# A change to a kernel

A Trainium2 kernel in Tile. Each change is traced through the code before it is run; then its result is given, and at the end why.

## The inputs

From the reference program:

~~~python
kernel_name = 'mk_perceiver_d1_seqx_r2_65d88d'
~~~

The reference program's inputs, by name, type and shape:

~~~text
x: float32 [1, 512, 512]
ctx_1024: float32 [1, 8192, 512]
L0_xattn_Wq: float32 [512, 1024]
L0_xattn_bq: float32 [1024]
L0_xattn_Wk: float32 [512, 1024]
L0_xattn_bk: float32 [1024]
L0_xattn_Wv: float32 [512, 1024]
L0_xattn_bv: float32 [1024]
L0_xattn_Wo: float32 [1024, 512]
L0_xattn_bo: float32 [512]
L0_attn_norm1_w: float32 [512]
L0_attn_norm2_w: float32 [512]
L0_attn_in_proj_w: float32 [2048, 512]
L0_attn_conv_w: float32 [1024, 1, 4]
L0_attn_conv_b: float32 [1024]
L0_attn_x_proj_w: float32 [64, 1024]
L0_attn_dt_proj_w: float32 [1024, 32]
L0_attn_dt_proj_b: float32 [1024]
L0_attn_A_log: float32 [1024, 16]
L0_attn_D: float32 [1024]
L0_attn_out_proj_w: float32 [512, 1024]
L0_attn_w1: float32 [2048, 512]
L0_attn_w3: float32 [2048, 512]
L0_attn_w2: float32 [512, 2048]
L0_ffn_router_w: float32 [16, 512]
L0_ffn_gate_up_w: float32 [16, 512, 1024]
L0_ffn_down_w: float32 [16, 512, 512]
L0_ffn_shared_gate_w: float32 [1024, 512]
L0_ffn_shared_up_w: float32 [1024, 512]
L0_ffn_shared_down_w: float32 [512, 1024]
~~~

## The kernel

This version passes the check below. Parts that the changes do not touch are left out, as marked.

~~~python
from contextlib import ExitStack
import concourse.bass as bass
import concourse.tile as tile
from concourse import mybir
from concourse.masks import make_identity
from concourse._compat import with_exitstack
F16 = mybir.dt.float16
F32 = mybir.dt.float32
U16 = mybir.dt.uint16
AF = mybir.ActivationFunctionType
ALU = mybir.AluOpType
AX = mybir.AxisListType
PSUM = bass.MemoryType.PSUM
DRAM = bass.MemoryType.DRAM
P = 128
NQ = 512
DM = 512
NC4 = DM // P
NPAIR = 8
CH = 512
NCH = 8192 // CH
NT = CH // P
WS = 16.0
WF = 64.0
PSHIFT = 6.93
NOV, MOV = 7, 2
VW = 130
NPASS = NPAIR // 2
NDC = NCH // 2
HQ = NQ // 2
NSTEP = 32
PASSN = 16 * (4 * 2592 + 8 * 406) + 2 * 2592 + 600
LAST = 8000
XR = 2 * DM + 4
PACE = (1.3, 1.6)
NWE = 20
@with_exitstack
def perceiver_layer(ctx: ExitStack, tc: tile.TileContext, a: dict, out: bass.AP):
    nc = tc.nc
    const = ctx.enter_context(tc.tile_pool(name="const", bufs=1))
    scr = ctx.enter_context(tc.tile_pool(name="scr", bufs=1, space=DRAM))
    ident = const.tile([P, P], F32, name="ident")
    make_identity(nc, ident)
    x_sb = const.tile([P, 4, DM], F32, name="x_sb")
    oT = const.tile([P, 2, NPAIR, NQ], F16, name="oT", tag="big16")
    oTh, oTl = oT[:, 0], oT[:, 1]
    ctx_d = [scr.tile([P, 2, 2, 2, CH], F16, name=f"ctx_d{c}") for c in range(NCH)]
    v_d = [
        [scr.tile([P, 2 * NT, 4, VW], F16, name=f"v_d{g}_{c}") for c in range(NDC)]
        for g in range(NPASS)
    ]
    k_d = [[scr.tile([P, 2, 2 * CH], F16, name=f"k_d{p}_{c}") for c in range(NDC)] for p in range(NPAIR)]
    mlp_d = {
        n: [scr.tile([P, 2, 1024], F16, name=f"{n}_d{i}") for i in range(k)]
        for n, k in (("inp", 8), ("outp", 4), ("w1", 8), ("w3", 8), ("w2", 8), ("rsg", 4), ("rsu", 4), ("rsd", 4), ("Wo", 4))
    }
    sum_d = scr.tile([NQ + P, DM], F32, name="sum_d")
    xd_d = scr.tile([(16 + NOV) * P, XR], U16, name="xd_d")
    def norm_stats(pool, src, tag):
        st = pool.tile([P, 4, 6], F32, name=f"st_{tag}", tag="st")
        mv = pool.tile([P, 4, 2], F32, name=f"mv_{tag}", tag="mv")
        for i in range(4):
            nc.vector.bn_stats(st[:, i, :], src[:, i, :])
            nc.vector.bn_aggr(mv[:, i, :], st[:, i, :])
        return mv
    def layernorm(pool, dst, src, tag, eps=1e-5):
        mv = norm_stats(pool, src, tag)
        rs = pool.tile([P, 4], F32, name=f"rs_{tag}", tag="rs")
        nc.vector.tensor_scalar(rs, mv[:, :, 1], eps, None, ALU.add)
        nc.scalar.activation(rs, rs, AF.Sqrt)
        nc.vector.reciprocal(rs, rs)
        for i in range(4):
            nc.vector.tensor_scalar(
                dst[:, i, :], src[:, i, :], mv[:, i, 0:1], rs[:, i : i + 1], ALU.subtract, ALU.mult
            )
    def rmsnorm(pool, dst, src, tag, eps=1e-6):
        mv = norm_stats(pool, src, tag)
        ms = pool.tile([P, 4], F32, name=f"ms_{tag}", tag="ms")
        nc.vector.tensor_mul(ms, mv[:, :, 0], mv[:, :, 0])
        nc.vector.tensor_add(ms, ms, mv[:, :, 1])
        nc.vector.tensor_scalar(ms, ms, eps, None, ALU.add)
        nc.scalar.activation(ms, ms, AF.Sqrt)
        nc.vector.reciprocal(ms, ms)
        for i in range(4):
            nc.vector.tensor_scalar(dst[:, i, :], src[:, i, :], ms[:, i : i + 1], None, ALU.mult)
    def transpose_split(src, hi, lo, scale=None, full=None):
        for d in range(NC4):
            pt = bank_j([P, NQ], F32, "pt_x")
            for i in range(4):
                nc.tensor.transpose(pt[:, i * P : (i + 1) * P], src[:, i, d * P : (d + 1) * P], ident)
            if scale is None:
                nc.scalar.copy(hi[:, d, :], pt)
                nc.vector.tensor_tensor(lo[:, d, :], pt, hi[:, d, :], ALU.subtract)
                if full is not None:
                    nc.scalar.copy(full[:, d, :], pt)
            else:
                sc = scale[:, d : d + 1]
                nc.scalar.activation(hi[:, d, :], pt, AF.Copy, scale=sc)
                nc.vector.scalar_tensor_tensor(lo[:, d, :], pt, sc, hi[:, d, :], ALU.mult, ALU.subtract)
    def split_dve(hi, lo, src):
        nc.vector.tensor_copy(hi, src)
        nc.vector.tensor_tensor(lo, src, hi, ALU.subtract)
    nc.scalar.preload_act_table_set("natural_log_exp_and_others")
    late, attn = ExitStack(), ExitStack()
    def R(es, name, bufs):
        return es.enter_context(tc.tile_pool(name=name, bufs=bufs, side="right", reuse_waits="tile"))
    ps_s = ctx.enter_context(tc.tile_pool(name="ps_s", bufs=2, space=PSUM))
    ps_o = ctx.enter_context(tc.tile_pool(name="ps_o", bufs=1, space=PSUM))
    ps_x = ctx.enter_context(tc.tile_pool(name="ps_x", bufs=2, space=PSUM))
    ps_j = ctx.enter_context(tc.tile_pool(name="ps_j", bufs=2, space=PSUM))
    jn = [0, True]
    def bank_j(shape, dtype, name):
        if jn[1]:
            jn[0] += 1
            if jn[0] % 3 == 0:
                return ps_o.tile(shape, dtype, name=name, tag="po1")
        return ps_j.tile(shape, dtype, name=name, tag="pj")
    L = R(late, "late", 1)
# ... lines 119 to 121 left out
    NB = 2
    btiles = []
    for i in range(NB):
        b = L.tile([P, 2, 2 * CH], F16, name=f"kb{i}")
# ... lines 126 to 128 left out
    NQT = 4
    qlms = []
    qhhs = [(L if i == (NPAIR - 1) % NQT else sb1).tile([P, 2, NQ], F16, name=f"qhh{i}") for i in range(NQT)]
    for i in range(NQT):
        t = (L if i == (NPAIR - 1) % NQT else sb1).tile([P, 2, NQ], F16, name=f"qlm{i}")
        nc.gpsimd.memset(t[64:128], 0.0)
        qlms.append(t)
    vss = [sb1.tile([P, 2, 4, VW], F16, name=f"vs{i}") for i in range(3)]
# ... lines 137 to 139 left out
    bq_sb = sb1.tile([P, NPAIR], F32, name="bq_sb")
    bk_sb = sb1.tile([P, NPAIR], F32, name="bk_sb")
    bv_sb = L.tile([P, NPAIR], F32, name="bv_sb")
# ... lines 143 to 146 left out
    def stage_w(src, n, tag, stage=("wst", 1), bufs=2):
        st = sb2.tile([P, NC4, n], F32, name=f"wst_{tag}", tag=stage[0], bufs=stage[1])
        nc.sync.dma_start(st, src)
        return lambda: split_w(st, n, tag, bufs)
    def split_w(st, n, tag, bufs):
        hi = sb2.tile([P, NC4, n], F16, name=f"wh_{tag}", tag=f"wh{tag}", bufs=bufs)
        lo = sb2.tile([P, NC4, n], F16, name=f"wl_{tag}", tag=f"wl{tag}", bufs=bufs)
        nc.scalar.activation(hi, st, AF.Copy, scale=WS)
        nc.vector.scalar_tensor_tensor(lo, st, WS, hi, ALU.mult, ALU.subtract)
        return hi, lo
    def load_w(*x, **k):
        return stage_w(*x, **k)()
    xTh = sb1.tile([P, NC4, NQ], F16, name="xTh")
    xTl = sb1.tile([P, NC4, NQ], F16, name="xTl")
    def first_norm():
        xn = sb2.tile([P, 4, DM], F32, name="xn", tag="runm0", bufs=1)
        layernorm(sb1, xn, x_sb, "ln0")
        transpose_split(xn, xTh, xTl)
        bo_bc = sb2.tile([P, DM], F32, name="bo_bc", tag="t2k", bufs=4)
        nc.sync.dma_start(bo_bc, a["bo"].to_broadcast((P, DM)))
        for i in range(4):
            nc.gpsimd.tensor_tensor(x_sb[:, i, :], x_sb[:, i, :], bo_bc, ALU.add)
    def mm3(ps, wh, wl, xh, xl, n, start=True, stop=True):
        for i in range(n):
            nc.tensor.matmul(ps, lhsT=wh(i), rhs=xh(i), start=start and i == 0, stop=False)
            nc.tensor.matmul(ps, lhsT=wh(i), rhs=xl(i), start=False, stop=False)
            nc.tensor.matmul(ps, lhsT=wl(i), rhs=xh(i), start=False, stop=stop and i == n - 1)
    state = [dict() for _ in range(NPAIR)]
    def qproj(p, w):
        wh, wl = w
        ps = bank_j([P, NQ], F32, f"psq{p}")
        mm3(ps, lambda i: wh[:, i, :], lambda i: wl[:, i, :], lambda i: xTh[:, i, :], lambda i: xTl[:, i, :], NC4)
        q32 = sb2.tile([P, NQ], F32, name="q32", tag="t2k", bufs=4)
        nc.scalar.activation(q32, ps, AF.Identity, bias=bq_sb[:, p : p + 1], scale=1.0 / WS)
        qh = sb2.tile([P, NQ], F16, name="qh", bufs=4)
        ql = sb2.tile([P, NQ], F16, name="ql", bufs=2)
        split_dve(qh, ql, q32)
        return qh, ql
    def qplace(p, qh, ql):
        qhh = qhhs[p % NQT]
        qlm = qlms[p % NQT]
        for hh in range(2):
            s = slice(hh * 64, hh * 64 + 64)
            nc.sync.dma_start(qhh[0:64, hh, :], qh[s])
            nc.sync.dma_start(qhh[64:128, hh, :], qh[s])
            nc.sync.dma_start(qlm[0:64, hh, :], ql[s])
        state[p]["q"] = qhh, qlm
    def ctx_first(c):
        t = []
        for j in (0, 2):
            u = sb3.tile([P, 2, 2, CH], F16, name="ctxc", tag="phl" if c % 2 else "ctxc", bufs=4)
            t.append(u)
            f = sb2.tile([P, 2, CH], F32, name="cf", tag="p32", bufs=3)
# ... lines 200 to 205 left out
            nc.sync.dma_start(ctx_d[c][:, j // 2], u)
        return t
    def ctx_load(c):
        t = []
        for j in range(2):
            u = sb3.tile([P, 2, 2, CH], F16, name="ctxc", tag="ctxc", bufs=4)
            nc.sync.dma_start(u, ctx_d[c][:, j])
            t.append(u)
        return t
    def kproj_units(p, c, ct, w, ks):
        wh, wl = w
# ... lines 217 to 223 left out
        hl = sb3.tile([P, 2, CH], F16, name="khl", bufs=4)
# ... lines 225 to 232 left out
    def vproj_units(g, c, ct, w, j):
# ... lines 234 to 237 left out
        for t in range(2):
            sl = slice((2 * j + t) * P, (2 * j + t + 1) * P)
            for i in range(NC4):
                nc.tensor.matmul(ps[:, t, :], lhsT=ct[i // 2][:, 0, i % 2, sl], rhs=wh[:, i, :], start=i == 0, stop=False)
                nc.tensor.matmul(ps[:, t, :], lhsT=ct[i // 2][:, 0, i % 2, sl], rhs=wl[:, i, :], start=False, stop=False)
                nc.tensor.matmul(ps[:, t, :], lhsT=ct[i // 2][:, 1, i % 2, sl], rhs=wh[:, i, :], start=False, stop=i == NC4 - 1)
                if i == 1 or (i == 3 and t == 0):
                    yield 648
        pv = ps.rearrange("p t (h d) -> p t h d", d=64)
# ... lines 247 to 251 left out
    def smax_units(c, i, qh, kh, runm, wide):
        if c == 0:
            runm[i] = sb2.tile([P, 4, 2, CH], F16, name=f"runm{i}", tag=f"runm{i}", bufs=1)
        for q2 in range(2):
            sf = sb3.tile([P, 2, 2, CH], F16, name="sf", bufs=2)
            pss = []
            for qi in range(2):
                qt = 2 * q2 + qi
                for hh in range(2):
                    s = slice(hh * 64, hh * 64 + 64)
                    pool, tag = (ps_s, "pss") if wide and qi else (ps_x, "px")
                    ps = pool.tile([P, CH], F32, name="psx", tag=tag)
# ... lines 264 to 278 left out
    def maxrow_units(p, i, runm):
        runm = runm[i]
        qlm = state[p]["q"][1]
        m = sb2.tile([P, 2, 4], F32, name="mx")
# ... lines 283 to 285 left out
        for _ in range(3):
# ... lines 287 to 289 left out
        r = sb2.tile([8, P], F16, name="mrow")
# ... lines 291 to 298 left out
    def main_load(p, c):
        b = btiles[bcount[0] % NB]
        bcount[0] += 1
        kd = k_d[p][c].rearrange("(h d) x n -> d x h n", h=2)
        k = L.tile([P, 2, 2 * CH], F16, name="k", bufs=2)
        nc.sync.dma_start(k[0:64], kd[:, 0])
        nc.sync.dma_start(k[64:128], kd[:, 1])
        nc.sync.dma_start(b[0:64], kd[:, 0])
        v = L.tile([P, 2 * NT, 2, VW], F16, name="v", bufs=3)
        nc.sync.dma_start(v, v_d[p // 2][c][:, :, 2 * (p % 2) : 2 * (p % 2) + 2])
        return k, b, v
    def scores(u, m, ld, sp, alone=False):
        p, h = u
# ... lines 312 to 315 left out
        for i in range(2):
# ... lines 317 to 319 left out
            ps = pool.tile([P, 2, HQ], F32, name="pss", tag=tag)
# ... lines 321 to 324 left out
        p32 = sp[0].tile([P, 2, 2, HQ], F32, name="p32", tag="p32", bufs=sp[2])
        phl = sp[1].tile([P, 2, 2, 2, HQ], F16, name="phl", tag="phl", bufs=4)
# ... lines 327 to 335 left out
        nc.vector.tensor_tensor(pl, p32, ph, ALU.subtract)
        return v, ph, pl
    def av(po, m, x):
        v, ph, pl = x
# ... lines 340 to 354 left out
    def unit_end(u, po, sp):
        p, h = u
        oq = sp.tile([P, 2, 2, 64], F32, name="oq", tag="oq", bufs=1)
        rl = sp.tile([P, 2, 2], F32, name="rl", tag="rl", bufs=1)
# ... lines 359 to 378 left out
    def filler():
        side = []
        def pump():
            while side:
                u = next(side[0], None)
                if u is not None:
                    yield u
                    break
                side.pop(0)
        def pass_weights(g):
            pr = (2 * g, 2 * g + 1)
            out = []
            for src, n, tag, bufs in (
                (a["Wk"][pr[0]], P, "k", 4), (a["Wk"][pr[1]], P, "k", 4), (a["Wv"][g], 256, "v", 2),
                (a["Wq"][pr[0]], P, "q", 2), (a["Wq"][pr[1]], P, "q", 2),
            ):
                w = stage_w(src, n, tag, bufs=bufs)
                yield None
                out.append(w())
            yield out[0:2], out[2], out[3:5]
        nw = None
        for g in range(NPASS):
# ... lines 401 to 414 left out
            for c in range(NCH):
                if c == NCH - 7 and g < NPASS - 1:
                    nws = pass_weights(g + 1)
                if c >= NCH - 7 and g < NPASS - 1:
                    nw = next(nws, None) or nw
                ct = nct
                nxt = g * NCH + c + 1
# ... lines 422 to 426 left out
                for n, gen in enumerate(gens):
                    for u in gen:
                        yield u
                        k += 1
                        if k % (2 if g else 4) == 0 or len(side) > 2:
                            yield from pump()
                if g == 0 and c == 0:
                    first_norm()
# ... lines 435 to 441 left out
            if g == NPASS - 1:
                while side:
                    yield from pump()
                    yield LAST / 10
            passes[0] = g + 1
    fill = filler()
    done = [0.0]
    def advance(ns):
        while done[0] < ns:
            u = next(fill, None)
            done[0] = 1e12 if u is None else done[0] + u
    PE = {mybir.EngineType.PE}
    ALL = PE | {mybir.EngineType.DVE, mybir.EngineType.Activation}
    def weight_prep():
        zero = sb2.tile([P, 2 * DM], F16, name="zero", tag="t2k", bufs=4)
        nc.gpsimd.memset(zero, 0.0)
        none = sb2.tile([P, 2, 1], mybir.dt.int32, name="none", bufs=1)
        nc.gpsimd.memset(none, 0)
        nc.gpsimd.iota(none[:, 0], pattern=[[0, 1]], base=NQ, channel_multiplier=1)
        for k in range(16 + NOV):
            rows = slice(k * P, (k + 1) * P)
            nc.sync.dma_start(xd_d[rows, 0 : 2 * DM], zero.bitcast(U16))
            nc.sync.dma_start(xd_d[rows, 2 * DM : XR], none.rearrange("p a o -> p (a o)").bitcast(U16))
            if k % 4 == 3 or k == 15 + NOV:
                yield
        nc.sync.dma_start(sum_d[NQ : NQ + P, :], zero.bitcast(F32))
        blocks = [(name, i, dst) for name in mlp_d for i, dst in enumerate(mlp_d[name])]
        def fetch(j):
            f = sb2.tile([P, 1024], F32, name="mpf", bufs=2)
            nc.sync.dma_start(f, a[blocks[j][0]][:, blocks[j][1]])
            return f
        nf = fetch(0)
        yield
        for j, (name, i, dst) in enumerate(blocks):
            f = nf
            if j + 1 < len(blocks):
                nf = fetch(j + 1)
            yield
            for h in range(2):
                sl = slice(h * 512, h * 512 + 512)
                hl = sb2.tile([P, 2, 512], F16, name="mph", tag="t2k", bufs=4)
# ... lines 483 to 489 left out
    NLAST = len(units) - 1
    LEAD = 27500
    loads = {}
    def load(j):
        if j < len(units) * NDC:
            loads[j] = main_load(units[j // NDC][0], j % NDC)
# ... lines 496 to 505 left out
    NFILL = 12 * NSTEP - 6
# ... lines 507 to 509 left out
    def drain():
        pu, pm, px = pend.pop(0)
        if pm == 0:
            po[:] = [ps_o.tile([P, 2, VW], F32, name=f"po{hh}", tag=f"po{hh}") for hh in range(2)]
        av(po, pm, px)
        if pm == NSTEP - 1:
            e = unit_end(pu, po, sp[0])
            next(e)
            enders.append(e)
    for n in range(NLAST * NSTEP):
# ... lines 520 to 526 left out
        if enders and m == 4:
            for _ in enders.pop(0):
                pass
        while len(pend) > (2 if m == 2 else 1):
            drain()
# ... lines 532 to 538 left out
    while enders:
        for _ in enders.pop(0):
            pass
    attn.close()
    ma.close()
# ... lines 544 to 558 left out
        for _ in range(2):
# ... lines 560 to 563 left out
    for _ in enders.pop(0):
        pass
    jn[1] = True
    while not ready:
        ready = next(tl)
    late.close()
    for _ in tl:
        pass
def tail(tc, a, out, const, scr, ident, x_sb, mlp_d, oT, sum_d, xd_d, psums):
    nc = tc.nc
    IW = 1.0 / WF
    H = 256
    I32 = mybir.dt.int32
    U32 = mybir.dt.uint32
    ps_s, ps_o, ps_x, bank_j = psums
# ... lines 579 to 581 left out
    def pool(st, name, side):
        return st.enter_context(tc.tile_pool(name=name, bufs=1, side=side, reuse_waits="tile"))
    T, F = pool(es, "T", "left"), pool(es, "F", "left")
    m1, m2 = pool(M, "m1", "left"), pool(M, "m2", "left")
    def acc(i):
        if i < 2:
            return ps_s.tile([P, DM], F32, name=f"acc{i}", tag="pss")
        nacc[0] += 1
        if nacc[0] % 3 == 0:
            return ps_o.tile([P, DM], F32, name="acc3", tag="po0")
        return ps_x.tile([P, DM], F32, name="acc4", tag="px")
    def lnexp():
        tc.keep_in_program_order(nc.scalar.preload_act_table_set("natural_log_exp_and_others"))
    def rsqrt(out_, t, n, tag):
        nc.scalar.activation(out_, t, AF.Ln)
        nc.scalar.activation(out_, out_, AF.Exp, scale=-0.5)
        w = T.tile([P, n], F32, name=f"nw_{tag}", tag=f"nwt{n}", bufs=2)
        nc.vector.tensor_mul(w, out_, out_)
        nc.vector.tensor_mul(w, w, t)
        nc.vector.tensor_scalar(w, w, -0.5, 1.5, ALU.mult, ALU.add)
        nc.vector.tensor_mul(out_, out_, w)
    def stats(src, n, tag):
        st = T.tile([P, n, 6], F32, name=f"st_{tag}", tag=f"st{n}", bufs=2)
        mv = T.tile([P, n, 2], F32, name=f"mv_{tag}", tag=f"mv{n}", bufs=2)
        for i in range(n):
            nc.vector.bn_stats(st[:, i, :], src[:, i, :])
            nc.vector.bn_aggr(mv[:, i, :], st[:, i, :])
        return mv
    def small(n, name):
        return T.tile([P, n], F32, name=name, tag=f"sm{n}", bufs=6)
    def transposeT(src, hi, lo, scale=None):
        for dd in (0, 2):
            pt = bank_j([P, 2, H], F32, "pt")
            for d in range(2):
                for i in range(2):
                    nc.tensor.transpose(
                        pt[:, d, i * P : (i + 1) * P], src[:, i, (dd + d) * P : (dd + d + 1) * P], ident
                    )
            if scale is None:
                nc.scalar.copy(hi[:, dd : dd + 2, :], pt)
                nc.vector.tensor_tensor(lo[:, dd : dd + 2, :], pt, hi[:, dd : dd + 2, :], ALU.subtract)
            else:
                for d in range(2):
                    sc = scale[:, dd + d : dd + d + 1]
                    nc.scalar.activation(hi[:, dd + d, :], pt[:, d], AF.Copy, scale=sc)
                    nc.vector.scalar_tensor_tensor(
                        lo[:, dd + d, :], pt[:, d], sc, hi[:, dd + d, :], ALU.mult, ALU.subtract
                    )
    def mm_block(ps, w, j, xh, xl, first=True):
        wr = w.rearrange("p x (b d m) -> p x b d m", b=2, d=NC4)
        for i in range(NC4):
            nc.tensor.matmul(ps, lhsT=wr[:, 0, j, i, :], rhs=xh[:, i, :], start=i == 0, stop=False)
            nc.tensor.matmul(ps, lhsT=wr[:, 0, j, i, :], rhs=xl[:, i, :], start=False, stop=False)
            nc.tensor.matmul(ps, lhsT=wr[:, 1, j, i, :], rhs=xh[:, i, :], start=False, stop=i == NC4 - 1)
    def mm_down(ps, xh, xl, w, j, start, stop):
        wh, wl = w[:, 0, j * 512 : j * 512 + 512], w[:, 1, j * 512 : j * 512 + 512]
        nc.tensor.matmul(ps, lhsT=xh, rhs=wh, start=start, stop=False)
        nc.tensor.matmul(ps, lhsT=xh, rhs=wl, start=False, stop=False)
        nc.tensor.matmul(ps, lhsT=xl, rhs=wh, start=False, stop=stop)
    nw = T.tile([P, 2, NC4], F32, name="nw")
    nc.sync.dma_start(nw[:, 0], a["nw1"])
    nc.sync.dma_start(nw[:, 1], a["nw2"])
    cw = m1.tile([P, 8, 4], F32, name="cw")
    cb = m1.tile([P, 8], F32, name="cb")
    Dv = m1.tile([P, 8], F32, name="Dv")
    Av = m1.tile([P, 8, 16], F32, name="Av")
# ... lines 648 to 651 left out
    one = m1.tile([P, 1], F32, name="one")
    nc.gpsimd.memset(one, 1.0)
    xpf = m2.tile([P, 8, 64], F32, name="xpf", tag="w2k", bufs=5)
    nc.sync.dma_start(xpf, a["xp"])
    xpw = m1.tile([P, 2, 8, 64], F16, name="xpw")
    nc.scalar.activation(xpw[:, 0], xpf, AF.Copy, scale=WF)
    nc.vector.scalar_tensor_tensor(xpw[:, 1], xpf, WF, xpw[:, 0], ALU.mult, ALU.subtract)
    dtw = m1.tile([P, 1024], F16, name="dtw")
    dtx = m1.tile([P, 2, H], F16, name="dtx")
# ... lines 661 to 663 left out
    for h in range(2):
        sl = slice(h * 512, h * 512 + 512)
        dtf = m2.tile([32, 512], F32, name="dtf", tag="w2k", bufs=5)
# ... lines 667 to 669 left out
        dbf = m2.tile([1, 512], F32, name="dbf", tag="w2k", bufs=5)
        nc.sync.dma_start(dbf, a["dtb"][:, sl])
        dbh = m2.tile([1, 2, 512], F16, name="dbh", tag="w2k", bufs=5)
# ... lines 673 to 677 left out
    u_sb = T.tile([P, 4, DM], F32, name="u_sb")
    xin = [m1.tile([P, 8, H], F32, name="xin0"), None]
    halo = m1.tile([P, 8, 3], F32, name="halo")
    nc.gpsimd.memset(halo, 0.0)
    carry = m1.tile([P, 8, 16], F32, name="carry")
    nc.gpsimd.memset(carry, 0.0)
    bc_d = [scr.tile([32, H], F32, name=f"bc_d{s}") for s in range(2)]
    def wload(n, i):
        w = F.tile([P, 2, 1024], F16, name="wpm", tag="wpm", bufs=5)
        nc.sync.dma_start(w, mlp_d[n][i])
        return w
    hT = [None, None]
    BC = [None, None]
    def prep(s):
# ... lines 692 to 710 left out
        h = F.tile([P, 2, DM], F32, name="h", tag="h", bufs=1)
# ... lines 712 to 719 left out
        hp = m2.tile([P, 2, NC4, H], F16, name="hT", bufs=2)
# ... lines 721 to 725 left out
        xs = m2.tile([P, 2, 8, H], F16, name="xs")
        xcs = []
        def silu_split(s, i, src):
            for j in range(2):
                e = 2 * i + j
                nc.scalar.activation(xin[s][:, e], src[:, j], AF.Silu, bias=cb[:, e : e + 1])
                nc.scalar.activation(xs[:, 0, e, :], src[:, j], AF.Silu, bias=cb[:, e : e + 1])
            es_ = slice(2 * i, 2 * i + 2)
            nc.vector.tensor_tensor(xs[:, 1, es_, :], xin[s][:, es_], xs[:, 0, es_, :], ALU.subtract)
        for i in range(4):
# ... lines 736 to 739 left out
            xp = m2.tile([P, 2, H + 3], F32, name="xp", bufs=2)
# ... lines 741 to 746 left out
            if s:
                dgs = []
                for j in range(2):
                    e = 2 * i + j
                    dg = m2.tile([P, 4, P], F32, name="dg", tag="w2k", bufs=5)
# ... lines 752 to 764 left out
            else:
                xc = m2.tile([P, 2, H], F32, name="xc", tag="w2k", bufs=5)
# ... lines 767 to 789 left out
        xd = m2.tile([64, H], F32, name="xd", tag="w2k", bufs=5)
# ... lines 791 to 799 left out
    def load_bc(s, k, pool_):
        bf = bc_d[s].rearrange("(o n) t -> o (n t)", o=1)
        for nq in range(4):
            x = pool_.tile([P, 4, H], F32, name=f"bc{k}{nq}")
            o = (k * 16 + nq * 4) * H
            nc.sync.dma_start(x.rearrange("p n t -> p (n t)"), bf[:, o : o + 4 * H].to_broadcast((P, 4 * H)))
            BC[s][k, nq] = x
    dlu = {}
    def delta(s, q):
# ... lines 809 to 812 left out
        w2 = lambda n: m2.tile([P, 2, H], F32, name=n, tag="w2k", bufs=5)
# ... lines 814 to 824 left out
        dl = m2.tile([P, 2, H], F32, name="dl", bufs=2)
        nc.vector.tensor_add(dl, rl, lg)
        du = m2.tile([P, 2, H], F32, name="du", bufs=2)
# ... lines 828 to 834 left out
        zs = m2.tile([P, 2, H], F32, name="zs", bufs=2)
# ... lines 836 to 839 left out
    def exps(g):
        s, b, nq = groups[g]
        dA = dAs[g % 3]
        for n in range(4):
            k = nq * 4 + n
            nc.scalar.activation(dA[:, n, 1:], dlu[s, b // 2][0][:, b % 2], AF.Exp, scale=Av[:, b, k : k + 1])
    def states(g):
        s, b, nq = groups[g]
        dA, hs = dAs[g % 3], hss[g % 3]
        du = dlu[s, b // 2][1]
        nc.vector.tensor_tensor(
            hs[:, :, 1:], BC[s][0, nq], du[:, b % 2].unsqueeze(1).to_broadcast((P, 4, H)), ALU.mult
        )
        hf = hs.rearrange("p n t -> p (n t)")
        nc.vector.tensor_tensor_scan(hf, dA.rearrange("p n t -> p (n t)"), hf, 0.0, ALU.mult, ALU.add)
    def carry_in(g):
        s, b, nq = groups[g]
        if s:
            nc.scalar.copy(hss[g % 3][:, :, 0], carry[:, b, nq * 4 : nq * 4 + 4])
    def carry_out(g):
        s, b, nq = groups[g]
        if not s:
            nc.scalar.copy(carry[:, b, nq * 4 : nq * 4 + 4], hss[g % 3][:, :, H])
    def outputs(g):
        s, b, nq = groups[g]
        hs = hss[g % 3]
        nc.vector.tensor_mul(hs[:, :, 1:], hs[:, :, 1:], BC[s][1, nq])
    pys = {}
    def sums(g):
        s, b, nq = groups[g]
        q, j = b // 2, b % 2
        if (s, q) not in pys:
            pys[s, q] = ps_s.tile([P, 2, H], F32, name="py", tag="pss")
        py, hs = pys[s, q], hss[g % 3]
        for n in range(4):
            nc.tensor.matmul(py[:, j, :], lhsT=ident, rhs=hs[:, n, 1:], start=nq + n == 0, stop=False)
        if nq == 3:
            nc.tensor.matmul(py[:, j, :], lhsT=dD[:, b], rhs=xin[s][:, b, :], start=False, stop=True)
    def gate(s, q, yT):
        zs = dlu.pop((s, q))[2]
        y = m2.tile([P, 2, H], F32, name="y", tag="w2k", bufs=5)
        nc.vector.tensor_mul(y, pys.pop((s, q)), zs)
        nc.scalar.copy(yT[:, 0, 2 * q : 2 * q + 2, :], y)
        yield
        nc.vector.tensor_tensor(yT[:, 1, 2 * q : 2 * q + 2, :], y, yT[:, 0, 2 * q : 2 * q + 2, :], ALU.subtract)
        yield
    def outproj(s, yT, h2):
        wout = [wload("outp", i) for i in range(4)]
        ts_ = slice(2 * s, 2 * s + 2)
        for i in range(2):
            px = bank_j([P, DM], F32, "px")
            for k in range(8):
                sl = slice(i * P, (i + 1) * P)
                mm_down(px, yT[:, 0, k, sl], yT[:, 1, k, sl], wout[k // 2], k % 2, k == 0, k == 7)
                if k % 4 == 3:
                    yield
            nc.vector.scalar_tensor_tensor(u_sb[:, 2 * s + i], px, IW, u_sb[:, 2 * s + i], ALU.mult, ALU.add)
        mv = stats(u_sb[:, ts_, :], 2, f"r2{s}")
        ms, rr = small(2, f"ms{s}"), small(2, f"rr{s}")
        nc.vector.tensor_mul(ms, mv[:, :, 0], mv[:, :, 0])
        nc.vector.tensor_add(ms, ms, mv[:, :, 1])
        nc.vector.tensor_scalar(ms, ms, 1e-6, None, ALU.add)
        yield
        rsqrt(rr, ms, 2, f"c{s}")
        yield
        h = F.tile([P, 2, DM], F32, name="h", tag="h", bufs=1)
        for i in range(2):
            nc.vector.tensor_scalar(h[:, i], u_sb[:, 2 * s + i], rr[:, i : i + 1], None, ALU.mult)
        nc.vector.tensor_add(x_sb[:, ts_, :], x_sb[:, ts_, :], u_sb[:, ts_, :])
        yield
        transposeT(h, h2[:, 0], h2[:, 1], scale=nw[:, 1])
        yield
    def ffn_ordered(s, h2, names, pm):
        nf = len(mlp_d[names[0]])
        def down(f2, gg, wd):
            for i in range(2):
                sl = slice(i * P, (i + 1) * P)
                for j in range(2):
                    k = 2 * f2 + j
                    mm_down(pm[i], gg[:, 0, j, sl], gg[:, 1, j, sl], wd, j, k == 0, k == 2 * nf - 1)
        prev = None
        for f2 in range(nf):
            wg, wu, wd = (wload(n, f2) for n in names)
            pg = bank_j([P, 2, H], F32, "pg")
            for j in range(2):
                mm_block(pg[:, j, :], wg, j, h2[:, 0], h2[:, 1])
            yield
            pu = bank_j([P, 2, H], F32, "pu")
            for j in range(2):
                mm_block(pu[:, j, :], wu, j, h2[:, 0], h2[:, 1])
            g = F2.tile([P, 2, H], F32, name="g32", bufs=2)
            nc.scalar.activation(g, pg, AF.Silu, scale=IW)
            yield
            if prev:
                down(*prev)
            nc.vector.scalar_tensor_tensor(g, pu, IW, g, ALU.mult, ALU.mult)
            gg = F2.tile([P, 2, 2, H], F16, name="gg", bufs=2)
            nc.scalar.copy(gg[:, 0], g)
            nc.vector.tensor_tensor(gg[:, 1], g, gg[:, 0], ALU.subtract)
            yield
            prev = f2, gg, wd
        down(*prev)
        yield
        for i in range(2):
            nc.vector.scalar_tensor_tensor(x_sb[:, 2 * s + i], pm[i], IW, x_sb[:, 2 * s + i], ALU.mult, ALU.add)
        yield
    rwf = T.tile([P, NC4, 16], F32, name="rwf")
    nc.sync.dma_start(rwf, a["rw"])
    rw = T.tile([P, 2, NC4, 16], F16, name="rw")
    nc.scalar.activation(rw[:, 0], rwf, AF.Copy, scale=WF)
    nc.vector.scalar_tensor_tensor(rw[:, 1], rwf, WF, rw[:, 0], ALU.mult, ALU.subtract)
    lg = T.tile([P, 4, 16], F32, name="lg")
    def ln2(s, xT):
        if callable(xT):
            xT = xT()
        ts_ = slice(2 * s, 2 * s + 2)
        mv = stats(x_sb[:, ts_, :], 2, f"l2{s}")
        v, r = small(2, f"lv{s}"), small(2, f"lr{s}")
        nc.vector.tensor_scalar(v, mv[:, :, 1], 1e-5, None, ALU.add)
        rsqrt(r, v, 2, f"d{s}")
        h = u_sb[:, ts_]
        for i in range(2):
            nc.vector.tensor_scalar(
                h[:, i], x_sb[:, 2 * s + i], mv[:, i, 0:1], r[:, i : i + 1], ALU.subtract, ALU.mult
            )
        yield xT
        transposeT(h, xT[:, 0], xT[:, 1])
        yield
        pl = bank_j([P, 2, 16], F32, "plg")
        for i in range(2):
            sl = slice(i * P, (i + 1) * P)
            n = 0
            for d in range(NC4):
                for x, y in ((0, 0), (0, 1), (1, 0)):
                    nc.tensor.matmul(
                        pl[:, i, :], lhsT=xT[:, x, d, sl], rhs=rw[:, y, d, :], start=n == 0, stop=n == 11
                    )
                    n += 1
        yield
        nc.scalar.activation(lg[:, ts_, :], pl, AF.Copy, scale=IW)
        yield
    MLP, RS = ("w1", "w3", "w2"), ("rsg", "rsu", "rsd")
    def h2tile():
        return F2.tile([P, 2, NC4, H], F16, name="h2", bufs=2)
    def wo_proj(s):
        w = [wload("Wo", i) for i in range(4)]
        for i in range(2 * s, 2 * s + 2):
            px = bank_j([P, DM], F32, "pwo")
            sl = slice(i * P, (i + 1) * P)
            for k in range(8):
                mm_down(px, oTh[:, k, sl], oTl[:, k, sl], w[k // 2], k % 2, k == 0, k == 7)
                if s and k % 4 == 3:
                    yield
            nc.vector.scalar_tensor_tensor(x_sb[:, i, :], px, IW, x_sb[:, i, :], ALU.mult, ALU.add)
            yield
    for _ in wo_proj(0):
        yield False
    for _ in prep(0):
        yield False
    for _ in delta(0, 0):
        pass
    yield True
    F2, m3 = pool(es, "F2", "right"), pool(M, "m3", "right")
    load_bc(0, 1, m3)
    dAs = [m3.tile([P, 4, H + 1], F32, name=f"dA{i}") for i in range(3)]
    hss = [m3.tile([P, 4, H + 1], F32, name=f"hs{i}") for i in range(3)]
    for t in dAs + hss:
        nc.gpsimd.memset(t[:, :, 0:1], 0.0)
    dD = m3.tile([P, 8, P], F32, name="dD")
    for e in range(8):
        nc.scalar.activation(dD[:, e], ident, AF.Copy, scale=Dv[:, e : e + 1])
    h2s = [h2tile() for _ in range(2)]
    mo = ExitStack()
    mo.enter_context(tc.manual_schedule(engines={mybir.EngineType.PE, mybir.EngineType.DVE, mybir.EngineType.Activation}))
    groups = [(s, b, nq) for s in range(2) for b in range(8) for nq in range(4)]
    seq = [(s, q) for s in range(2) for q in range(4)]
    yTs = [m3.tile([P, 2, 8, H], F16, name="yT", bufs=2)]
    def side0():
        yield from wo_proj(1)
        xin[1] = const.tile([P, 2, 8, H], F32, name="xin1", tag="big16")[:, 0]
        yield from prep(1)
    def side1():
        yield from outproj(0, yTs[0], h2s[0])
        yield from ffn_ordered(0, h2s[0], MLP, [acc(3), acc(3)])
        xT0 = h2tile()
        yield from ln2(0, xT0)
        yield from ffn_ordered(0, xT0, RS, [acc(3), acc(3)])
    sides = [side0(), side1()]
    due, given = 0.0, 0
    fixed = []
    exps(0)
    for g in range(64):
        s, b, nq = groups[g]
        i, r = g // 8, g % 8
        carry_in(g)
        if g:
            carry_out(g - 1)
        if g + 1 < 64:
            exps(g + 1)
        states(g)
        if g:
            outputs(g - 1)
        if g == 31:
            for _ in sides[0]:
                pass
            load_bc(1, 0, m1)
        if g == 32:
            load_bc(1, 1, m3)
        if g > 1:
            sums(g - 2)
        if r == 2 and i:
            gt_ = gate(*seq[i - 1], yTs[-1])
            next(gt_)
        if r == 3 and i:
            next(gt_)
            if seq[i] == (1, 0):
                yTs.append(m3.tile([P, 2, 8, H], F16, name="yT", bufs=2))
        if r == 3 and i < 7:
            if seq[i + 1] == (1, 0):
                for _ in sides[0]:
                    pass
            dl_ = delta(*seq[i + 1])
        if r in (3, 4, 5, 6) and i < 7:
            next(dl_)
        if s == 0 or g > 35:
            due += PACE[s]
            while given < due:
                given += 1
                next(sides[s], None)
    outputs(63)
    sums(62)
    sums(63)
    next(sides[1], None)
    gt_ = gate(1, 3, yTs[-1])
    next(gt_)
    next(sides[1], None)
    next(gt_)
    for n, _ in enumerate(outproj(1, yTs[-1], h2s[1])):
        if n >= 4:
            next(sides[1], None)
    M.close()
    G, g2 = pool(es, "G", "left"), pool(es, "g2", "left")
    def piece(k, t, i):
        sl = slice(i * 1024, i * 1024 + 1024)
        if k < 16:
            s = a[t][:, k, sl]
        else:
            s = a[t][:, bass.ds(regs[k - 16], 1), sl].rearrange("p o n -> p (o n)")
        f = g2.tile([P, 1024], F32, name="wef", bufs=6)
        nc.sync.dma_start(f, s)
        if t == "gu":
            w = g2.tile([P, 2, 1024], F16, name="we", bufs=NWE)
        else:
            w = F.tile([P, 2, 1024], F16, name="wpm", tag="wpm", bufs=5)
        nc.scalar.activation(w[:, 0], f, AF.Copy, scale=WF)
        nc.vector.scalar_tensor_tensor(w[:, 1], f, WF, w[:, 0], ALU.mult, ALU.subtract)
        W[k, t, i] = w
    W = {}
    lt = G.tile([P, P], F16, name="lt")
    ones = G.tile([P, P], F16, name="ones")
    nc.gpsimd.memset(ones, 1.0)
    nc.gpsimd.memset(lt, 1.0)
    nc.gpsimd.affine_select(
        out=lt, in_=lt, pattern=[[1, P]], compare_op=ALU.is_gt, fill=0.0, base=0, channel_multiplier=-1
    )
    id16 = G.tile([P, P], F16, name="id16")
    nc.vector.tensor_copy(id16, ident)
    io16 = G.tile([P, 16], F32, name="io16")
    nc.gpsimd.iota(io16, pattern=[[1, 16]], base=0, channel_multiplier=0, allow_small_or_imprecise_dtypes=True)
    one16 = G.tile([P, 16], F32, name="one16")
    nc.gpsimd.memset(one16, 1.0)
    oii = G.tile([P, NOV + 1], I32, name="oii")
    sent = []
    def route():
        xf = const.tile([P, 4, XR], U16, name="xf", tag="big16")
        xv = xf[:, :, 0 : 2 * DM].bitcast(F16)
        nc.scalar.copy(xv[:, :, 0:DM], u_sb)
        yield
        nc.vector.tensor_tensor(xv[:, :, DM : 2 * DM], u_sb, xv[:, :, 0:DM], ALU.subtract)
        nc.gpsimd.iota(xf[:, :, 2 * DM : 2 * DM + 2].bitcast(I32), pattern=[[1, 4], [0, 1]], base=0, channel_multiplier=4)
        mx = G.tile([P, 4, 8], F32, name="mx8")
        ix = G.tile([P, 4, 8], U32, name="ix8")
        for i in range(4):
            nc.vector.max(mx[:, i, :], lg[:, i, :])
            nc.vector.max_index(ix[:, i, :], mx[:, i, :], lg[:, i, :])
        ef = G.tile([P, 4, 2], F32, name="ef")
        nc.vector.tensor_copy(ef, ix[:, :, 0:2])
        gt = G.tile([P, 4, 2], F32, name="gt")
        yield
        nc.scalar.activation(gt, mx[:, :, 0:2], AF.Sigmoid)
        oh = G.tile([P, 2, 4, 16], F32, name="oh")
        iob = io16.unsqueeze(1).to_broadcast((P, 4, 16))
        for j in range(2):
            nc.vector.tensor_tensor(
                oh[:, j], iob, ef[:, :, j : j + 1].to_broadcast((P, 4, 16)), ALU.is_equal
            )
        oht = G.tile([P, 4, 16], F16, name="oht")
        nc.vector.tensor_add(oht, oh[:, 0], oh[:, 1])
        yield
        yield
        prk = bank_j([P, 5, 16], F32, "prk")
        for i in range(5):
            n = min(i, 4)
            if i < 4:
                nc.tensor.matmul(prk[:, i, :], lhsT=lt, rhs=oht[:, i, :], start=True, stop=n == 0)
            for k in range(n):
                nc.tensor.matmul(
                    prk[:, i, :], lhsT=ones, rhs=oht[:, k, :], start=i == 4 and k == 0, stop=k == n - 1
                )
        yield
        rk = G.tile([P, 5, 16], F32, name="rk")
        nc.vector.tensor_copy(rk, prk)
        ov = G.tile([P, 16], F32, name="ov")
        nc.vector.tensor_scalar(ov, rk[:, 4, :], 128.0, None, ALU.is_gt)
        for th in (256.0, 384.0):
            nc.vector.scalar_tensor_tensor(ov, rk[:, 4, :], th, ov, ALU.is_gt, ALU.add)
        inc = G.tile([P, 16], F32, name="inc")
        nc.vector.tensor_tensor_scan(inc, one16, ov, 0.0, ALU.mult, ALU.add)
        ahi = G.tile([P, 16], F32, name="ahi")
        nc.vector.tensor_sub(ahi, inc, ov)
        nc.vector.tensor_sub(ahi, ahi, io16)
        nc.vector.tensor_scalar(ahi, ahi, 128.0, 15.0 * P, ALU.mult, ALU.add)
        sl3 = G.tile([P, 4, 16], F32, name="sl3")
        nc.vector.tensor_scalar(sl3, rk[:, 0:4, :], 128.0, None, ALU.is_ge)
        nc.vector.tensor_mul(sl3, sl3, ahi.unsqueeze(1).to_broadcast((P, 4, 16)))
        nc.vector.tensor_add(sl3, sl3, rk[:, 0:4, :])
        e128 = G.tile([P, 16], F32, name="e128")
        nc.vector.tensor_scalar(e128, io16, 128.0, None, ALU.mult)
        nc.vector.tensor_add(sl3, sl3, e128.unsqueeze(1).to_broadcast((P, 4, 16)))
        sf_ = G.tile([P, 2, 4], F32, name="slf")
        tmp = G.tile([P, 2, 4, 16], F32, name="tmp")
        for j in range(2):
            nc.vector.tensor_mul(tmp[:, j], oh[:, j], sl3)
            nc.vector.tensor_reduce(sf_[:, j], tmp[:, j], axis=AX.X, op=ALU.add)
        sg = G.tile([P, 2, 4], U32, name="sg")
        nc.vector.tensor_copy(sg, sf_)
        gs = G.tile([P, 4, 2], F32, name="gs")
        nc.vector.tensor_scalar(gs, gt, IW, None, ALU.mult)
        for j in range(2):
            nc.gpsimd.tensor_copy(xf[:, :, XR - 2 : XR].bitcast(F32), gs[:, :, j : j + 1])
            for i in range(4):
                d = nc.gpsimd.indirect_dma_start(
                    out=xd_d[:], out_offset=bass.IndirectOffsetOnAxis(ap=sg[:, j, i : i + 1], axis=0),
                    in_=xf[:, i], in_offset=None,
                )
                for o in sent:
                    tc.declare_no_dep(d.ins, o.ins, reason="every slot is one token's: the rows differ")
                sent.append(d)
        yield
        ct = G.tile([P, NOV, 16], F32, name="ct")
        nc.vector.tensor_tensor(
            ct,
            inc.unsqueeze(1).to_broadcast((P, NOV, 16)),
            io16[:, 0:NOV].unsqueeze(2).to_broadcast((P, NOV, 16)),
            ALU.is_le,
        )
        oid = G.tile([P, NOV + 1], F32, name="oid")
        nc.vector.tensor_reduce(oid[:, 0:NOV], ct, axis=AX.X, op=ALU.add)
        nc.vector.tensor_scalar(oid[:, 0:NOV], oid[:, 0:NOV], 15.0, None, ALU.min)
        nc.vector.tensor_copy(oid[:, NOV : NOV + 1], inc[:, 15:16])
        nc.vector.tensor_copy(oii, oid)
        yield
    mlp1 = ffn_ordered(1, h2s[1], MLP, [acc(0), acc(1)])
    pre = iter(range(NWE))
    def early():
        n = next(pre, None)
        if n is not None:
            piece(n // 4, "gu", n % 4)
    for n, _ in enumerate(mlp1):
        if n % 3 == 1:
            early()
    l1, ro, n = ln2(1, h2tile), route(), 0
    xT1 = next(l1)
    for _ in sides[1]:
        n += 1
        if n in (3, 5, 7):
            next(l1, None)
        elif n > 7:
            next(ro, None)
        if n % 3 == 1:
            early()
    for _ in l1:
        pass
    for _ in ffn_ordered(1, xT1, RS, [acc(3), acc(3)]):
        next(ro, None)
        early()
    for _ in ro:
        pass
    def moe_load(k, queue):
        if k > lastk[0]:
            return
        xds[k] = g2.tile([P, XR], U16, name="xd", bufs=6)
        r = queue.dma_start(xds[k], xd_d[k * P : (k + 1) * P, :])
        for o in sent:
            tc.add_manual_dep(
                r.ins, o.ins.name, mybir.DependencyInfo(mybir.DependencyClass.Sync, mybir.DependencyReason.DATA),
                reason="rows of every scatter",
            )
    xds, lastk = {}, [0]
    def moe_in(k):
        xd = xds.pop(k)
        pt = bank_j([P, 2, NC4, P], F16, "pxd")
        for x in range(2):
            for d in range(NC4):
                o = x * DM + d * P
                nc.tensor.transpose(pt[:, x, d, :], xd[:, o : o + P].bitcast(F16), id16)
        xk = g2.tile([P, 2, NC4, P], F16, name="xk", bufs=2)
        return xk, pt, xd[:, 2 * DM : 2 * DM + 2].bitcast(U32), xd[:, 2 * DM + 2 : XR].bitcast(F32)
    def moe_up(k, xk):
        pg = bank_j([P, NC4, P], F32, "pmg")
        pu = bank_j([P, NC4, P], F32, "pmu")
        for d in range(NC4):
            w = W.pop((k, "gu", d))
            for n, (x, y) in enumerate(((0, 0), (1, 0), (0, 1))):
                for o, ps in ((0, pg), (512, pu)):
                    for c in range(NC4):
                        nc.tensor.matmul(
                            ps[:, c], lhsT=w[:, y, o + c * P : o + (c + 1) * P], rhs=xk[:, x, d, :],
                            start=d == 0 and n == 0 and c == 0, stop=d == 3 and n == 2, skip_group_check=True,
                        )
        return pg, pu
    def moe_mid(pg, pu):
        g = F2.tile([P, NC4, P], F32, name="mg", tag="g32", bufs=2)
        nc.scalar.activation(g, pg, AF.Silu, scale=IW)
        nc.vector.scalar_tensor_tensor(g, pu, IW, g, ALU.mult, ALU.mult)
        yield
        gg = F2.tile([P, 2, NC4, P], F16, name="mgg", tag="gg", bufs=2)
        nc.scalar.copy(gg[:, 0], g)
        nc.vector.tensor_tensor(gg[:, 1], g, gg[:, 0], ALU.subtract)
        yield gg
    def moe_down(k, gg):
        py = acc(k % 4)
        for c in range(NC4):
            w = W[k, "dn", c // 2]
            for n, (x, y) in enumerate(((0, 0), (0, 1), (1, 0))):
                nc.tensor.matmul(
                    py, lhsT=gg[:, x, c, :], rhs=w[:, y, (c % 2) * 512 : (c % 2) * 512 + 512],
                    start=c == 0 and n == 0, stop=c == 3 and n == 2,
                )
        return py
    def moe_out(py, row, gate_):
        yo = g2.tile([P, DM], F32, name="myo", tag="yo", bufs=4)
        nc.scalar.activation(yo, py, AF.Copy, scale=gate_)
        nc.gpsimd.indirect_dma_start(
            out=sum_d[:], out_offset=bass.IndirectOffsetOnAxis(ap=row, axis=0), in_=yo, in_offset=None,
            compute_op=ALU.add,
        )
    def moe(ks, ready):
# ... lines 1288 to 1291 left out
        def split(n):
            n = min(n, len(todo), free[0])
            free[0] -= n
            for _ in range(n):
                k, i = todo.pop(0)
                piece(k, "gu", i)
            return n
        lastk[0] = last
        for k in range(ks[0], ks[0] + 3):
# ... lines 1301 to 1303 left out
        nc.scalar.copy(xin_[0], xin_[1])
        prev, out_ = None, None
        for k in ks:
            if out_:
# ... lines 1308 to 1324 left out
            if k < last:
                piece(k + 1, "dn", 0)
            if prev:
                out_ = moe_down(*prev[0:2]), *prev[2]
            prev = k, gg, to
        if out_:
            moe_out(*out_)
        moe_out(moe_down(*prev[0:2]), *prev[2])
    regs = [nc.sync.value_load(oii[0:1, k : k + 1], min_val=0, max_val=15) for k in range(NOV)]
    nc.gpsimd.dma_start(sum_d[0:NQ].rearrange("(p i) d -> p i d", i=4), x_sb)
# ... lines 1335 to 1344 left out
_OUTS = [((P, 4, DM), "float32")]
def _arrange(i):
# ... lines 1347 to 1353 left out
    dn = f("L0_ffn_down_w").reshape(16, NC4, P, DM).transpose(2, 0, 1, 3).reshape(P, 16, 2048)
    return {
        "x": f("x")[0].reshape(4, P, DM).transpose(1, 0, 2),
        "ctx": f("ctx_1024")[0].T.reshape(NC4, P, NCH, CH).transpose(2, 1, 0, 3),
# ... lines 1358 to 1386 left out
def kernel(**inputs):
    import numpy as _np
    import concourse.bacc as _bacc
    import concourse.tile as _tile
    from concourse import mybir as _mybir
    from concourse.bass_utils import run_bass_kernel_spmd as _run
    nc = _bacc.Bacc("TRN2", target_bir_lowering=False, num_devices=1)
    arrays, args = {}, {}
    for name, v in _arrange(inputs).items():
        v = _np.ascontiguousarray(v)
        arrays[f"in_{name}_dram"] = v
        args[name] = nc.dram_tensor(f"in_{name}_dram", v.shape, _mybir.dt.from_np(v.dtype), kind="ExternalInput").ap()
    out = nc.dram_tensor("out_0_dram", (P, 4, DM), F32, kind="ExternalOutput").ap()
# ... lines 1400 to 1402 left out
    got = r.results[0]["out_0_dram"]
    return _np.ascontiguousarray(got.transpose(1, 0, 2)).reshape(1, NQ, DM)
~~~

## The check

Each version is built for the chip and then run in the instruction-level simulator with its race detector on. The run must end, and the outputs must be finite and agree with the reference within bounds. A version can fail by a data race, a semaphore race, a deadlock, NaN or inf, wrong values, a read of memory that it has not written, or a refusal by the build. The simulator fills memory that was never written with NaN and refuses most reads of bytes that still belong to an earlier tile. Tile gives a tile its slot at its first write; tiles of one tag take their slots in the order in which the code first writes them, while other ready work may be reordered; a deadlock over slots is found when the kernel is built.

## Change 1, to the kernel above

~~~diff
--- before.py
+++ after.py
@@ -32,7 +32,7 @@
 PASSN = 16 * (4 * 2592 + 8 * 406) + 2 * 2592 + 600
 LAST = 8000
 XR = 2 * DM + 4
-PACE = (1.3, 1.6)
+PACE = (1.3, 1.5)
 NWE = 20
 @with_exitstack
 def perceiver_layer(ctx: ExitStack, tc: tile.TileContext, a: dict, out: bass.AP):
@@ -909,7 +909,7 @@
         yield
         transposeT(h, h2[:, 0], h2[:, 1], scale=nw[:, 1])
         yield
-    def ffn_ordered(s, h2, names, pm):
+    def ffn_ordered(s, h2, names, pm, lo=0, hi=None):
         nf = len(mlp_d[names[0]])
         def down(f2, gg, wd):
             for i in range(2):
@@ -918,7 +918,7 @@
                     k = 2 * f2 + j
                     mm_down(pm[i], gg[:, 0, j, sl], gg[:, 1, j, sl], wd, j, k == 0, k == 2 * nf - 1)
         prev = None
-        for f2 in range(nf):
+        for f2 in range(lo, hi or nf):
             wg, wu, wd = (wload(n, f2) for n in names)
             pg = bank_j([P, 2, H], F32, "pg")
             for j in range(2):
@@ -940,6 +940,8 @@
             prev = f2, gg, wd
         down(*prev)
         yield
+        if prev[0] < nf - 1:
+            return
         for i in range(2):
             nc.vector.scalar_tensor_tensor(x_sb[:, 2 * s + i], pm[i], IW, x_sb[:, 2 * s + i], ALU.mult, ALU.add)
         yield
@@ -1023,7 +1025,9 @@
         yield from ffn_ordered(0, h2s[0], MLP, [acc(3), acc(3)])
         xT0 = h2tile()
         yield from ln2(0, xT0)
-        yield from ffn_ordered(0, xT0, RS, [acc(3), acc(3)])
+        rs0.extend([xT0, [acc(3), acc(3)]])
+        yield from ffn_ordered(0, xT0, RS, rs0[1], 0, 2)
+    rs0 = []
     sides = [side0(), side1()]
     due, given = 0.0, 0
     fixed = []
@@ -1077,6 +1081,8 @@
     for n, _ in enumerate(outproj(1, yTs[-1], h2s[1])):
         if n >= 4:
             next(sides[1], None)
+    for _ in sides[1]:
+        pass
     M.close()
     G, g2 = pool(es, "G", "left"), pool(es, "g2", "left")
     def piece(k, t, i):
@@ -1210,7 +1216,7 @@
             early()
     l1, ro, n = ln2(1, h2tile), route(), 0
     xT1 = next(l1)
-    for _ in sides[1]:
+    for _ in ffn_ordered(0, rs0[0], RS, rs0[1], 2, 4):
         n += 1
         if n in (3, 5, 7):
             next(l1, None)
~~~

### Trace

1. The hunks, in order.
   - `PACE` second entry goes from 1.6 to 1.5: fewer `side1` advances per group, for groups 36 to 63.
   - `ffn_ordered` gains `lo=0, hi=None`: a sub-range of `f2`. It touches tags `wpm`, `g32`, `gg`, `bank_j` banks and `pm`.
   - An early `return` after the last `down` and its yield, if `prev[0] < nf - 1`: skips the `x_sb` add.
   - `side1` stores `xT0` and two `acc(3)` tiles in `rs0` and runs RS only for `f2` 0 and 1.
   - A drain of `sides[1]` before `M.close()`.
   - The late loop over `sides[1]` becomes `ffn_ordered(0, rs0[0], RS, rs0[1], 2, 4)`: longer lives for `xT0` (tag `h2`, bufs=2) and for two PSUM banks.

2. Advance counts. `due` reaches 1.3·32 = 41.6 after group 31, so `given` is 42. Groups 36 to 63 are 28 trips at 1.5, giving 83.6, so `given` is 84 and `side1` gets 42 advances in the loop. Its yields are: `outproj` 8, MLP 8·3 + 2 = 26 (34 total), `ln2` 4 (38), RS half 2·3 + 1 = 7 (45). Two more `next` calls precede `outproj(1)`, making 44. Then `n >= 4` gives four more: advance 45 is the last yield, advance 46 takes the `return`, and the rest hit the `None` default. The drain finds nothing left. `rs0.extend` runs on advance 39, long before `rs0[0]` is used; `rs0 = []` stands before any generator runs.

3. Does `outproj(1)` find weight slots? `wout = [wload("outp", i) for i in range(4)]` takes four of `wpm`'s five slots. At advance 44 the RS half stands just past `prev = f2, gg, wd` for `f2` = 1, so only one `wd` is pending: 4 + 1 = 5. Nothing of `side1` is advanced until `n` = 4, the fifth yield, by which point both `i` trips of `outproj(1)` have issued all matmuls on `wout`. The old pace stood at advance 47, also after a third yield, so the phase is the same. The count fits exactly.

4. Accumulation across the split. `mm_down(..., k == 0, k == 2 * nf - 1)` with nf = 4: the first half has k = 0..3, start at 0, no stop; the second has k = 4..7, no start, stop at 7. Could another start clear the written bits in between? Each `pm` is [P, 512] F32, 2 KiB, one whole bank, and the Trainium skill's PSUM page confines a start's clearing to the bank and quadrants written. So the question is whether those banks stay held. If `nacc` starts at 0 (its line is left out), `acc(3)` calls 3 and 4 give `po0` and `px`; whatever its start, the number of calls and their order are unchanged. Between the halves, `mlp1` uses `acc(0)`, `acc(1)`, tag `pss`; `bank_j` uses `pj` and `po1`. The next `acc(3)` pair is made only for `ffn_ordered(1, xT1, RS, ...)`, after the second half has emitted its `x_sb` add. The partial sums survive.

5. The skipped add. In half one `prev[0]` is 1 < 3, so it returns; in half two `prev[0]` is 3, so both adds run once. Full calls have `hi or nf` = nf and `prev[0]` = nf − 1, so they are unaffected. `ln2(0)` has read `x_sb[:, 0:2]` before, `ln2(1)` reads `x_sb[:, 2:4]`: values keep their order.

6. Lifetime of `xT0` in tag `h2`, two slots. First writes come in this order: `h2s[0]` (advance 8 region), `xT0` (advance 36), `h2s[1]` (end of `outproj(1)`), then `xT1`. Call the slots A, B; `h2s[1]` reuses A, whose MLP reads were emitted by advance 34. Now `xT0` in B is read until `f2` = 3 in the late loop. `xT1` is first written by `transposeT` at n = 3, when `f2` = 2 is done and `f2` = 3 is not yet emitted. Suspicion: would `xT1` wait for B, with ACT's copy waiting on PE matmuls that follow it in program order? PE would then issue the two transposes and `pg`, and `pu` would need the bank of the first unread transpose: a cycle. This needs `xT1` to be given B. At that point A's tile, `h2s[1]`, is finished: `mlp1` was emitted whole, and its last read of `h2s[1]` precedes its last `down`. Slots are taken from a free pool, so A is the free one and B is not. `xT1` goes into A, waiting only for PE work earlier in the order.

7. The late loop's eight yields, by hand. n = 1 `pg`, 2 `pu`, 3 `gg`; `next(l1)` does the transposes and splits. n = 4, 5 are `f2` = 3; at 5 `l1` issues `pl`. n = 6 runs `down` for `f2` = 2 and reads `pu`. n = 7 runs `down` for `f2` = 3, then `l1` writes `lg`. n = 8 adds into `x_sb`, then starts `route`. Banks: `pl` is unread from n = 5 to 7, with `pu` also unread only until 6; no `bank_j` call falls in that window. `pg` of `f2` = 3 reuses the bank of `pu` of `f2` = 2, read before yield 3; `pu` and `pl` reuse the transposes' banks, read at n = 3. At most three live in three banks, so nothing blocks.

8. `route` starts at n = 8, earlier than before. Its first step copies `u_sb`; both halves were written by `ln2(0)` and by the first `next(l1)`. `xf` shares `big16` with `xin1`, whose last read is in `sums(63)`, well before. `lg` rows 2 and 3 are written at n = 7, and are read in route's second step.

9. `early()`: `mlp1` gives 9 pieces, the late loop 3 (n = 1, 4, 7), the last RS up to 14; the iterator stops at 20, as `NWE` wants. All 20 `gu` pieces of `early()` exist before `moe`; the middle of `moe` is left out but receives the same 20 entries.

10. Pools and tags. `F`, `F2` and the PSUM pools outlive `M.close()`; `xT0` and `pm` belong to them. `wpm`, `gg` and `g32` of half one are all consumed at advance 45, so half two starts with `prev = None` and no slots held. No tile was enlarged.

11. Weighing: no fault was followed to a failure. The riskiest new access is the first write of `xT1` while `xT0` is still live. It is closed by `mlp1` having finished with `h2s[1]` before `next(l1)` at n = 3, which leaves a free slot; a strictly rotating slot choice would be the way to a deadlock. The forecast is a pass.

Verdict before the run: it passes the check (chance of passing: 77 in 100).

### Result

The version passed the check.

## Why change 1 passed

A near version deadlocked:

~~~text
DeadlockException: Deadlock detected!
Tile wpm_31831 (needed by I-31832, InstDMACopy from kernel.py::687) is waiting for a slot of tag 'wpm' (without tag= or offset=, a tile's tag is its name) of pool 'F' (bufs=5); all of that tag's slots are held by wpm_31621, wpm_31710, wpm_31712, wpm_31766, wpm_31829.
Tile pg_31835 (needed by I-31836, InstMatmult from kernel.py::633) is waiting for a slot of tag 'po1' of pool 'ps_o' (bufs=1); all of that tag's slots are held by pg_31714.
[cut]
~~~

From that version to this one:

~~~diff
--- before.py
+++ after.py
@@ -33,5 +33,5 @@
 LAST = 8000
 XR = 2 * DM + 4
-PACE = (1.3, 1.3)
+PACE = (1.3, 1.5)
 NWE = 20
 @with_exitstack
@@ -910,5 +910,5 @@
         transposeT(h, h2[:, 0], h2[:, 1], scale=nw[:, 1])
         yield
-    def ffn_ordered(s, h2, names, pm):
+    def ffn_ordered(s, h2, names, pm, lo=0, hi=None):
         nf = len(mlp_d[names[0]])
         def down(f2, gg, wd):
@@ -919,5 +919,5 @@
                     mm_down(pm[i], gg[:, 0, j, sl], gg[:, 1, j, sl], wd, j, k == 0, k == 2 * nf - 1)
         prev = None
-        for f2 in range(nf):
+        for f2 in range(lo, hi or nf):
             wg, wu, wd = (wload(n, f2) for n in names)
             pg = bank_j([P, 2, H], F32, "pg")
@@ -941,4 +941,6 @@
         down(*prev)
         yield
+        if prev[0] < nf - 1:
+            return
         for i in range(2):
             nc.vector.scalar_tensor_tensor(x_sb[:, 2 * s + i], pm[i], IW, x_sb[:, 2 * s + i], ALU.mult, ALU.add)
@@ -1024,5 +1026,7 @@
         xT0 = h2tile()
         yield from ln2(0, xT0)
-        yield from ffn_ordered(0, xT0, RS, [acc(3), acc(3)])
+        rs0.extend([xT0, [acc(3), acc(3)]])
+        yield from ffn_ordered(0, xT0, RS, rs0[1], 0, 2)
+    rs0 = []
     sides = [side0(), side1()]
     due, given = 0.0, 0
@@ -1078,4 +1082,6 @@
         if n >= 4:
             next(sides[1], None)
+    for _ in sides[1]:
+        pass
     M.close()
     G, g2 = pool(es, "G", "left"), pool(es, "g2", "left")
@@ -1211,5 +1217,5 @@
     l1, ro, n = ln2(1, h2tile), route(), 0
     xT1 = next(l1)
-    for _ in sides[1]:
+    for _ in ffn_ordered(0, rs0[0], RS, rs0[1], 2, 4):
         n += 1
         if n in (3, 5, 7):
~~~

The riskiest place is the start of `mlp1` while `side1` is suspended. Both draw on `wpm` (bufs=5) and `bank_j`, and nothing resumes `side1` until `mlp1` is exhausted.

Near version: at 1.3, `side1` gets 36 advances in the loop, then 2, then 4 beside `outproj(1)`. That makes 42: the yield after `pg` of `f2` = 1 in RS. Held there are `wd` of `f2` = 0, `wu` and `wd` of `f2` = 1, and one unread bank. From id spacing these are likely wpm_31621, wpm_31710, wpm_31712 and pg_31714. `mlp1` then adds wpm_31766 (likely its first `wd`) and wpm_31829 (likely its next `wg`). wpm_31831 finds no slot, and pg_31835 waits on pg_31714. The instructions that would release them come later in the manual order.

Here `yield from ffn_ordered(0, xT0, RS, rs0[1], 0, 2)` ends the half at advance 45 of 48 available, after `down(*prev)`. The added drain of `sides[1]` enforces that end before `mlp1`. Only `xT0` and two `pm` banks, which `mlp1` does not need, cross it.

The earlier passing kernel stood at advance 51, all `down` calls done: the pace protected it.

The deciding rule, slots held until their tiles' last use, fits the message, which lists what holds all of that tag's slots.

On a chip. No chip run of this version is shown, and a pass in the simulator leaves that open.

The trace in hindsight. Steps 2 and 10 reached the deciding facts: `side1` is finished and its weight slots are consumed before `mlp1`. They never said that `mlp1` would otherwise starve; step 11 ranked `xT1` first instead.

Step 3 is false in "stands just past `prev = f2, gg, wd`": advance 44 is the third yield of `f2` = 1, which precedes that assignment. `prev` still names `f2` = 0, whose `down` is already issued. One pending `wd` is still the right count, so 4 + 1 = 5 holds.

The other counts recompute: 84 given, 45 and 46, eight late yields, 9 + 3 pieces. The pass settles the build doubts over `xT1`'s slot in step 6 and the bank rotation in step 7. The start of `nacc` rested on a left-out line.

To carry over. When a pace constant or a split moves where an interleaved generator pauses, count its yields to the pause and list the tag slots and unread PSUM banks it holds there. Then check that the next code, run to its end before the generator resumes, fits in what remains.
